# A change to a kernel

A Trainium2 kernel in raw Bass. Each change is traced through the code before it is run; then its result is given, and at the end why.

## The inputs

From the reference program:

~~~python
kernel_name = 'mk_seq_postln_d2_jaxref_r8_32e182'
~~~

The reference program's inputs, by name, type and shape:

~~~text
L0_attn_x: float32 [4, 1024, 128]
L0_attn_qkv_w: float32 [128, 384]
L0_attn_qkv_b: float32 [384]
L0_attn_out_w: float32 [128, 128]
L0_attn_out_b: float32 [128]
L0_attn_g_attn: float32 [128]
L0_attn_b_attn: float32 [128]
L0_attn_g1: float32 [128]
L0_attn_b1: float32 [128]
L0_attn_g2: float32 [128]
L0_attn_b2: float32 [128]
L0_attn_w_ctx: float32 [128, 128]
L0_attn_w_x: float32 [128, 128]
L0_attn_b_inl: float32 [128]
L0_attn_ff_w1: float32 [128, 512]
L0_attn_ff_b1: float32 [512]
L0_attn_ff_w2: float32 [512, 128]
L0_attn_ff_b2: float32 [128]
L0_ffn_weight: float32 [128, 128]
L0_ffn_disha: float32 [64, 128]
L1_attn_Wqkv: float32 [128, 384]
L1_attn_bqkv: float32 [384]
L1_attn_Wout: float32 [128, 128]
L1_attn_bout: float32 [128]
L1_ffn_W1: float32 [128, 512]
L1_ffn_b1: float32 [512]
L1_ffn_W2: float32 [512, 128]
L1_ffn_b2: float32 [128]
~~~

## The kernel

This version passes the check below. Parts that the changes do not touch are left out, as marked.

~~~python
import concourse.bass as bass
from concourse import mybir
from collections import namedtuple
from contextlib import ExitStack
F32 = mybir.dt.float32
BF16 = mybir.dt.bfloat16
ALU = mybir.AluOpType
ACT = mybir.ActivationFunctionType
AX_X = mybir.AxisListType.X
P = 128
B, SEQ, D = 4, 1024, 128
H, HD = 16, 8
FF = 512
ITERS = 8
DT = 0.1
EPS = 1e-5
TOK = B * SEQ
TILES = TOK // P
BANK = 512
CH = 512
CT = CH // P
QPART = (0, 0, 0, 1, 1, 2)
KPART = (0, 1, 2, 0, 1, 0)
NPROD = len(QPART)
PARTS = 3
MROW = NPROD * HD
ROWS = 64
GH = 4
PAIRS = GH // 2
NG = H // GH
QT = SEQ // P
QH = SEQ // CH
NGRP = B * NG
NPER = NGRP * QH
SCALE = 1.0 / float(HD) ** 0.5
BF16_ONES = 1.0 + 0x3F80 / 2 ** 23
def part_runs(order):
    out = []
    for j, part in enumerate(order):
        if out and part == order[j - 1] + 1:
            out[-1][2] += 1
        else:
            out.append([j, part, 1])
    return out
LOADS = 2 * 16 * (len(part_runs(QPART)) + len(part_runs(KPART)))
W_AT = {}
# ... lines 47 to 51 left out
W_COLS = _at
C_AT = {n: i for i, n in enumerate(
    ("bq0", "bk0", "bo0", "g_attn", "b_attn", "g1", "b1", "g2", "b2", "b_inl", "f0", "f1", "f2", "f3",
     "bq1", "bk1", "h0", "h1", "h2", "h3"))}
R_AT = {n: i for i, n in enumerate(("bv0", "fb2", "bv1", "bo1", "hb2"))}
def pairs_by_width(w):
    return [tuple(range(PAIRS))] if w * PAIRS <= BANK else [(h2,) for h2 in range(PAIRS)]
def max_units(causal):
    out = []
    for qt in range(QT):
        keys = (qt + 1) * P if causal else SEQ
        for n, at in enumerate(range(0, keys, BANK)):
            w = min(BANK, keys - at)
            out += [(qt // CT, pairs, qt, n, at, w) for pairs in pairs_by_width(w)]
    return out
def key_steps(causal):
    return [(qh, kt, max(0, kt * P - qh * CH) if causal else 0) for qh in range(QH) for kt in range(QT)
            if not causal or kt * P < (qh + 1) * CH]
def key_units(steps):
    return [(n, pairs) for n, (_, _, lo) in enumerate(steps) for pairs in pairs_by_width(CH - lo)]
Stage = namedtuple("Stage", "sync gpsimd scalar vector tensor")
def stage_semaphores(nc, ctx, prefix):
    return lambda n: ctx.enter_context(nc.semaphore(f"{prefix}_{n}"))
def load_group(sp, scr, slots, loaded, g):
    b, u = divmod(g, NG)
    for side, order in enumerate((QPART, KPART)):
        for j, part, n in part_runs(order):
            heads = scr[side][part * HD:(part + n) * HD, u * GH:(u + 1) * GH, b * SEQ:(b + 1) * SEQ]\
                .rearrange("d (h two) t -> two d h t", two=2)
            for par in range(2):
                sp.dma_start(slots[side][u][ROWS * par + j * HD:ROWS * par + (j + n) * HD, :, :], heads[par])\
                    .then_inc(loaded[u], 16)
class Units:
    def __init__(self):
        self.max_unit, self.key_unit, self.step, self.step_last = [], [], [], []
        self.m_ends, self.k_ends, self.first_step, self.last_step = [], [], [], []
        self.first_unit, self.masks = [], [0]
        for layer in range(2):
            causal = layer == 0
            steps, units = key_steps(causal), max_units(causal)
            kunits = key_units(steps)
            assert len(kunits) == len(units)
            for g in range(layer * NGRP, (layer + 1) * NGRP):
                u0, s0 = len(self.max_unit), len(self.step)
                self.first_unit.append(u0)
                for qh in range(QH):
                    self.m_ends.append(u0 + max(k for k, x in enumerate(units) if x[0] == qh) + 1)
                    self.k_ends.append(u0 + max(k for k, x in enumerate(kunits) if steps[x[0]][0] == qh) + 1)
                    mine = [s0 + n for n, s in enumerate(steps) if s[0] == qh]
                    self.first_step.append(mine[0])
                    self.last_step.append(mine[-1])
                self.max_unit += [(g,) + x + (causal,) for x in units]
                self.key_unit += [(g, s0 + n, pairs) for n, pairs in kunits]
                for n, (qh, kt, lo) in enumerate(steps):
                    cut = causal and kt * P >= qh * CH
                    self.step.append((g, qh, kt, lo, cut))
                    self.step_last.append(u0 + max(k for k, x in enumerate(kunits) if x[0] == n))
                    self.masks.append(self.masks[-1] + cut)
        self.end = [len(self.max_unit) // 1 if layer else self.first_unit[NGRP] for layer in range(2)]
        self.steps_end = [self.last_step[NPER - 1] + 1, len(self.step)]
    def order(self, layer):
        start = self.end[0] if layer else 0
        qs = range(layer * NPER, (layer + 1) * NPER)
        ks = [start] + [self.k_ends[q] for q in qs]
        longest = max(e - s for s, e in zip(ks, ks[1:QH + 1]))
        ahead = longest + 10
        out = []
        for i in range(start, self.end[layer]):
            out += [(i, ("key", i)), (i - ahead, ("max", i))]
        for m in range(self.first_step[qs[0]], self.steps_end[layer]):
            last = self.step_last[m]
            if m == 0 or self.step_last[m - 1] == last - 1:
                out.append((last + 2, ("weigh", m, 0, 1)))
            else:
                out += [(last + 2, ("weigh", m, 0, 2)), (last + 3, ("weigh", m, 1, 2))]
        for q in qs:
            out += [(self.m_ends[q] - ahead, ("split", q)), (self.m_ends[q] - 1 - ahead + 4, ("turn_max", q)),
                    (self.k_ends[q] + 3, ("evacuate", q)), (self.k_ends[q] + 4, ("turn_out", q))]
        kinds = ("split", "key", "max", "weigh", "evacuate", "turn_max", "turn_out")
        return [(t - start, e) for t, e in sorted(out, key=lambda x: (x[0], kinds.index(x[1][0]), x[1][1:]))]
def attention(nc, ctx, all_units, place, scr, scr_m, slots, loaded, handed, v_tm, attn_tm, ident, mask2, id2, ident_bf,
              halved, pT, ps):
    PRING, MCOLS = 4, GH * CT
    u = all_units
    def sb(n, shape, dt):
        return ctx.enter_context(nc.sbuf_tensor(f"l_{n}", shape, dt))
    sem = stage_semaphores(nc, ctx, "l")
    Qs, Ks = slots
    vs = [sb(f"vs{i}", [P, QT, GH, 32], F32) for i in range(2)]
    negp = [sb(f"negp{i}", [P, GH, CT, 2], F32) for i in range(2)]
    negm = [sb(f"negm{i}", [P, GH, CT], F32) for i in range(2)]
    rest = sb("rest", [P, MCOLS], F32)
    parts = [sb(f"parts{i}", [P, 3, MCOLS], BF16) for i in range(2)]
    msp = [sb(f"msp{i}", [3 * MCOLS, P], BF16) for i in range(2)]
    outT = sb("outT", [P, CH], F32)
    rc = sb("rc", [P, CT, GH], F32)
    pv_ps = [ps[:, (6 + i) * BANK:(7 + i) * BANK] for i in range(2)]
    def slot(entry):
        n = place.slot[entry]
        return ps[:, 2 * n * BANK:(2 * n + 2) * BANK].rearrange("p (two c) -> p two c", two=2)
    max_rows = [sem(f"max_rows{i}") for i in range(4)]
    (scored, reduced, masked, evacuated, out_turned, recips, max_split, split_part,
     max_turned, max_copied, max_stored, v_clear, v_ready, cleared, joined) = (sem(n) for n in (
         "scored reduced masked evacuated out_turned recips max_split split_part "
         "max_turned max_copied max_stored v_clear v_ready cleared joined").split())
    keyed, exped, weighed, normed = handed.keyed, handed.exped, handed.weighed, handed.normed
    def load(sp, g):
        layer, at = divmod(g, NGRP)
        if at % NG == 0:
            sp.wait_ge(handed.written[layer][at // NG], 32)
        load_group(sp, scr[layer], slots, loaded[layer], at)
    def sync(sp, entry):
        if entry[0] == "load":
            if entry[1] == 0:
                sp.wait_ge(handed.ones_set, NG)
            elif entry[1] == NGRP:
                sp.wait_ge(keyed, u.end[0])
            load(sp, entry[1])
        elif entry[0] == "key":
            g = u.key_unit[entry[1]][0]
            if entry[1] == u.first_unit[g] and g % NGRP + 3 < NGRP:
                if g % NGRP:
                    sp.wait_ge(keyed, u.first_unit[g] + 1)
                elif g:
                    sp.wait_ge(keyed, u.end[0])
                load(sp, g + 3)
        elif entry[0] == "turn_max":
            q = entry[1]
            g, qh = divmod(q, QH)
            layer, at = divmod(q, NPER)
            sp.wait_ge(max_copied, q + 1)
            sp.dma_start(scr_m[layer][at, :, :], msp[q % 2][:, :]).then_inc(max_stored, 16)
            sp.wait_ge(max_stored, 16 * (q + 1))
            mine = scr_m[layer][at, :, :].rearrange("(s h two t) c -> two s h t c", s=3, two=2, t=CT)
            for par in range(2):
                dst = Qs[g % NG][ROWS * par + MROW:ROWS * par + MROW + 3, :, qh * CH:(qh + 1) * CH]
                sp.dma_start(dst.rearrange("p h (t c) -> p h t c", c=P), mine[par]).then_inc(max_rows[q % 4], 16)
    def clear_values(pool):
        for i in range(2):
            pool.memset(vs[i][:, :, :, :], 0.0).then_inc(v_clear, 1)
        pool.wait_ge(v_clear, 2)
        for i in range(2):
            pool.memset(vs[i][:, :, :, HD:HD + 1], 1.0).then_inc(v_clear, 1)
        pool.wait_ge(v_clear, 4)
    def values(pool, g):
        layer, at = divmod(g, NGRP)
        b, n = divmod(at, NG)
        pool.wait_ge(handed.v_made[layer], b + 1)
        if g >= 2:
            pool.wait_ge(weighed, u.last_step[QH * (g - 2) + QH - 1] + 1)
        pool.tensor_copy(vs[g % 2][:, :, :, 0:HD],
                         v_tm[:, b * QT:(b + 1) * QT, n * GH * HD:(n + 1) * GH * HD]
                         .rearrange("p t (h d) -> p t h d", d=HD)).then_inc(v_ready, 1)
    def gpsimd(pool, entry):
        if entry[0] == "load":
            if entry[1] % NGRP == 0:
                values(pool, entry[1])
        elif entry[0] == "split":
            q = entry[1]
            flat, to = negm[q % 2].rearrange("p h t -> p (h t)"), parts[q % 2]
            pool.wait_ge(joined, q + 1)
            if q >= 2:
                pool.wait_ge(max_turned, q - 1)
            pool.tensor_copy(to[:, 0, :], flat).then_inc(split_part, 1)
            pool.wait_ge(split_part, 3 * q + 1)
            pool.tensor_tensor(rest[:, :], flat, to[:, 0, :], ALU.subtract).then_inc(split_part, 1)
            pool.wait_ge(split_part, 3 * q + 2)
            pool.tensor_copy(to[:, 1, :], rest[:, :]).then_inc(split_part, 1)
            pool.wait_ge(split_part, 3 * q + 3)
            pool.tensor_tensor(to[:, 2, :], rest[:, :], to[:, 1, :], ALU.subtract).then_inc(max_split, 1)
        elif entry[0] == "key":
            g, m, _ = u.key_unit[entry[1]]
            _, _, _, lo, cut = u.step[m]
            if entry[1] == u.first_unit[g] + 4 and (g + 1) % NGRP:
                values(pool, g + 1)
            if cut and u.step_last[m] == entry[1]:
                pool.wait_ge(exped, u.step_last[m] + 1)
                blk = pT[m % PRING][:, :, lo:lo + P]
                pool.affine_select(out=blk, in_=blk, compare_op=ALU.is_ge, fill=0.0, base=0,
                                   pattern=[[0, GH], [1, P]], channel_multiplier=-1).then_inc(masked, 1)
    def scalar(act, entry):
        if entry[0] == "key":
            g, m, pairs = u.key_unit[entry[1]]
            lo, layer = u.step[m][3], g // NGRP
            if entry[1] == u.first_unit[layer * NGRP]:
                act.wait_ge(handed.written[layer][1], 32)
                act.wait_ge(handed.written[layer][2], 32)
                act.wait_ge(handed.v_mm[layer], 3)
            act.wait_ge(keyed, entry[1] + 1)
            if m >= PRING:
                act.wait_ge(weighed, m - PRING + 1)
            src = slot(entry)[:, :, 0:len(pairs) * (CH - lo)].rearrange("p two (h c) -> p two h c", h=len(pairs))
            dst = pT[m % PRING].rearrange("p (h two) c -> p two h c", two=2)[:, :, pairs[0]:pairs[-1] + 1, lo:CH]
            act.activation(dst, src, ACT.Exp, scale=SCALE).then_inc(exped, 1)
        elif entry[0] == "evacuate":
            q = entry[1]
            act.wait_ge(weighed, u.last_step[q] + 1)
            if q:
                act.wait_ge(out_turned, q)
            act.activation(outT[:, :], pv_ps[q % 2], ACT.Copy).then_inc(evacuated, 1)
        elif entry[0] == "turn_max":
            q = entry[1]
            act.wait_ge(max_turned, q + 1)
            if q >= 2:
                act.wait_ge(max_stored, 16 * (q - 1))
            src = slot(entry)[0:3 * MCOLS, 0, 0:P // 2].bitcast(BF16)
            act.activation(msp[q % 2][:, :], src, ACT.Copy).then_inc(max_copied, 1)
    def clear_maxima(dve):
        dve.memset(negp[0][:, :, :, 1], 3.0e38).then_inc(cleared, 1)
        dve.memset(negp[1][:, :, :, 1], 3.0e38).then_inc(cleared, 1)
        dve.wait_ge(cleared, 2)
    def vector(dve, entry):
        if entry[0] == "max":
            g, qh, pairs, qt, part, at, w, _ = u.max_unit[entry[1]]
            q = g * QH + qh
            dve.wait_ge(scored, entry[1] + 1)
            src = slot(entry)[:, :, 0:len(pairs) * w].rearrange("p two (h k) -> p two h k", h=len(pairs))
            dst = negp[q % 2].rearrange("p (h two) t n -> p two h t n", two=2)[
                :, :, pairs[0]:pairs[-1] + 1, qt - qh * CT, part]
            dve.tensor_reduce(dst, src, AX_X, ALU.max, negate=True).then_inc(reduced, 1)
            if entry[1] + 1 == u.m_ends[q]:
                dve.wait_ge(reduced, u.m_ends[q])
                if q >= 2:
                    dve.wait_ge(max_split, q - 1)
                dve.tensor_tensor(negm[q % 2][:, :, :], negp[q % 2][:, :, :, 0], negp[q % 2][:, :, :, 1], ALU.min)\
                    .then_inc(joined, 1)
        elif entry[0] == "turn_out":
            q = entry[1]
            layer, at = divmod(q // QH, NGRP)
            qh = q % QH
            b, n = divmod(at, NG)
            if n == 0 and qh == 0:
                dve.wait_ge(handed.parted[layer][0], b + 1)
            src = slot(entry)[:, 0, :].rearrange("p (t h c) -> p t h c", t=CT, h=GH)
            dve.wait_ge(out_turned, q + 1)
            if q:
                dve.wait_ge(normed, q)
            dve.reciprocal(rc[:, :, :], src[:, :, :, HD]).then_inc(recips, 1)
            dve.wait_ge(recips, q + 1)
            dst = attn_tm[:, b * QT + qh * CT:b * QT + (qh + 1) * CT, n * GH * HD:(n + 1) * GH * HD]
            dve.tensor_tensor(dst.rearrange("p t (h d) -> p t h d", d=HD), src[:, :, :, 0:HD],
                              rc[:, :, :].unsqueeze(3).to_broadcast([P, CT, GH, HD]), ALU.mult)\
                .then_inc(normed, 1)
    def slot_free(pe, entry):
        if place.before[entry] is None:
            return
        kind, i = place.before[entry]
        if kind == "max":
            pe.wait_ge(reduced, i + 1)
        elif kind == "key":
            pe.wait_ge(exped, i + 1)
        elif kind == "turn_max":
            pe.wait_ge(max_copied, i + 1)
        elif kind == "turn_out":
            pe.wait_ge(normed, i + 1)
        elif kind == "first":
            pe.wait_ge(handed.v_made[0], i + 1)
        elif kind == "mid":
            pe.wait_ge(handed.v_made[1], i + 1)
        else:
            pe.wait_ge(handed.out_made, i + 1)
    def tensor(pe, entry):
        if entry[0] == "max":
            g, qh, pairs, qt, part, at, w, causal = u.max_unit[entry[1]]
            s = g % NG
            if entry[1] == u.first_unit[g]:
                pe.wait_ge(loaded[g // NGRP][s], LOADS * (g % NGRP // NG + 1))
            if entry[1] == 0:
                pe.wait_ge(halved, 8 * 16)
            slot_free(pe, entry)
            to = slot(entry)
            for i, h2 in enumerate(pairs):
                outs = [to[:, par, i * w:(i + 1) * w] for par in range(2)]
                for par in range(2):
                    r = ROWS * par
                    last = pe.matmul(outs[par], Qs[s][r:r + MROW, h2, qt * P:(qt + 1) * P],
                                     Ks[s][r:r + MROW, h2, at:at + w], start=True, stop=True)
                if causal and at + w == (qt + 1) * P:
                    for j in range(2):
                        for par in range(2):
                            r = ROWS * par
                            last = pe.matmul(outs[par][:, w - P:w], id2[r:r + ROWS, j, :], mask2[r:r + ROWS, j, :],
                                             start=False, stop=True, skip_group_check=True)
            last.then_inc(scored, 1)
        elif entry[0] == "key":
            g, m, pairs = u.key_unit[entry[1]]
            _, qh, kt, lo, _ = u.step[m]
            s, w = g % NG, CH - lo
            q = g * QH + qh
            if m == u.first_step[q] and pairs[0] == 0:
                pe.wait_ge(max_rows[q % 4], 32 * (q // 4 + 1))
            slot_free(pe, entry)
            to = slot(entry)
            for i, h2 in enumerate(pairs):
                for par in range(2):
                    r = ROWS * par
                    last = pe.matmul(to[:, par, i * w:(i + 1) * w], Ks[s][r:r + MROW + 3, h2, kt * P:(kt + 1) * P],
                                     Qs[s][r:r + MROW + 3, h2, qh * CH + lo:(qh + 1) * CH], start=True, stop=True)
            last.then_inc(keyed, 1)
        elif entry[0] == "weigh":
            _, m, piece, of = entry
            g, qh, kt, lo, cut = u.step[m]
            q = g * QH + qh
            if piece == 0:
                if cut:
                    pe.wait_ge(masked, u.masks[m + 1])
                else:
                    pe.wait_ge(exped, u.step_last[m] + 1)
                if m == u.first_step[g * QH]:
                    pe.wait_ge(v_ready, g + 1)
                if m == u.first_step[q]:
                    if q % NPER < 2:
                        pe.wait_ge(handed.v_made[g // NGRP], B)
                    if q >= 2:
                        pe.wait_ge(evacuated, q - 1)
            wide = (CH - lo) // of
            a = lo + piece * wide
            for h in range(GH):
                last = pe.matmul(pv_ps[q % 2][32 * h:32 * h + 32, a:a + wide], vs[g % 2][:, kt, h, :],
                                 pT[m % PRING][:, h, a:a + wide], start=m == u.first_step[q] and piece == 0,
                                 stop=True, skip_group_check=True)
            if piece == of - 1:
                last.then_inc(weighed, 1)
        elif entry[0] == "turn_max":
            q = entry[1]
            slot_free(pe, entry)
            pe.wait_ge(max_split, q + 1)
            to = slot(entry)[0:3 * MCOLS, 0, 0:P // 2].bitcast(BF16)
            pe.transpose(to, parts[q % 2].rearrange("p s c -> p (s c)"), ident_bf).then_inc(max_turned, 1)
        elif entry[0] == "turn_out":
            q = entry[1]
            slot_free(pe, entry)
            pe.wait_ge(evacuated, q + 1)
            to = slot(entry)[:, 0, :]
            for t in range(CT):
                last = pe.transpose(to[:, t * P:(t + 1) * P], outT[:, t * P:(t + 1) * P], ident)
            last.then_inc(out_turned, 1)
    def bank_free(pe, what):
        slot_free(pe, what)
    return Stage(sync, gpsimd, scalar, vector, tensor), clear_values, clear_maxima, bank_free, evacuated, v_ready
class Norms:
    STATS = {("first", "norm"): 0, ("mid", "turn_out"): 1, ("mid", "turn_xs"): 2, ("mid", ("down", 3)): 3,
             ("mid", "lin"): 4, ("last", "norm5"): 5, ("last", "norm6"): 6}
    SCALES = {("first", "scale"): 0, ("mid", "scale1"): 1, ("mid", "scale2"): 2, ("mid", "scale3"): 3,
              ("mid", "scale4"): 4, ("last", "scale5"): 5, ("last", "scale6"): 6}
    def __init__(self, ctx, nc, consts, order):
        sem = stage_semaphores(nc, ctx, "n")
        self.eps, self.neg_half, self.zero = consts
        self.stats_in, self.mean_var, self.eps_added, self.rooted, self.shifted, self.scaled, self.scaled_too = (
            sem(n) for n in ("stats_in", "mean_var", "eps_added", "rooted", "shifted", "scaled", "scaled_too"))
        def count(table):
            mine = [(table[e[0], e[1]], e[2]) for e in order if len(e) == 3 and (e[0], e[1]) in table]
            return {x: n + 1 for n, x in enumerate(mine)}
        self.stats_no, self.scale_no = count(self.STATS), count(self.SCALES)
        self.root_no = self.scale_no
class RowNorm:
    def __init__(self, ctx, nc, norms, which):
        def sb(n, shape):
            return ctx.enter_context(nc.sbuf_tensor(f"n{which}_{n}", shape, F32))
        self.norms, self.which = norms, which
        self.bst, self.mv = sb("bst", [P, B, QT, 6]), sb("mv", [P, B, QT, 2])
        self.ve, self.minus = sb("ve", [P, B, QT]), sb("minus", [P, B, QT])
        self.rs, self.shift = sb("rs", [P, B, QT]), sb("shift", [P, B, QT])
    def halves(self):
        return [(half, range(half * QT // 2, (half + 1) * QT // 2)) for half in range(2)]
    def stats(self, dve, b, src):
        at = 2 * self.norms.stats_no[self.which, b] - 1
        for half, tiles in self.halves():
            for t in tiles:
                last = dve.bn_stats(self.bst[:, b, t, :], src[:, t * P:(t + 1) * P])
            last.then_inc(self.norms.stats_in, 1)
            dve.wait_ge(self.norms.stats_in, at + half)
            for t in tiles:
                last = dve.bn_aggr(self.mv[:, b, t, :], self.bst[:, b, t, :])
            last.then_inc(self.norms.mean_var, 1)
# ... lines 427 to 445 left out
    def scale(self, act, b, src, dst):
        at = 2 * self.norms.root_no[self.which, b] - 1
        act.wait_ge(self.norms.shifted, (at + 1) // 2)
        for t in self.halves()[0][1]:
            last = act.activation(dst[:, t * P:(t + 1) * P], src[:, t * P:(t + 1) * P], ACT.Identity,
                                  bias=self.shift[:, b, t:t + 1], scale=self.rs[:, b, t:t + 1])
        last.then_inc(self.norms.scaled, 1)
    def scale_rest(self, dve, b, src, dst):
        dve.wait_ge(self.norms.rooted, 2 * self.norms.root_no[self.which, b])
        for t in self.halves()[1][1]:
            last = dve.tensor_scalar(dst[:, t * P:(t + 1) * P], src[:, t * P:(t + 1) * P], self.mv[:, b, t, 0:1],
                                     self.rs[:, b, t:t + 1], ALU.subtract, ALU.mult)
        last.then_inc(self.norms.scaled_too, 1)
    def wait_scaled(self, eng, b):
        eng.wait_ge(self.norms.scaled, self.norms.scale_no[self.which, b])
        eng.wait_ge(self.norms.scaled_too, self.norms.scale_no[self.which, b])
def turn_batch(pe, bank, src, ident):
    for t in range(QT):
        last = pe.transpose(bank[:, t * P:(t + 1) * P], src[:, t * P:(t + 1) * P], ident)
    return last
def batch_mm(pe, bank, weight, src, start=True):
    for i in range(QH):
        last = pe.matmul(bank[:, i * CH:(i + 1) * CH], weight, src[:, i * CH:(i + 1) * CH], start=start, stop=True,
                         skip_group_check=not start)
    return last
def batch_tokens_out(pe, bank, src, weight):
    for t in range(QT):
        last = pe.matmul(bank[:, t * P:(t + 1) * P], src[:, t * P:(t + 1) * P], weight, start=True, stop=True)
    return last
BETA = (1.0 - DT) ** 0.5
def rows(t):
    return t.rearrange("p (t f) -> p t f", f=P)
def batch_of(t, b):
    return t[:, b * QT:(b + 1) * QT, :].rearrange("p t f -> p (t f)")
def parts_of(work):
    return work[:, 0:3, :].rearrange("p a t -> p (a t)").bitcast(BF16).rearrange("p (s j t) -> p s j t", s=2, j=PARTS)
FIRST_STEPS = ["norm", "scale", "turn", "q", "k", "v"]
def first_stage(nc, ctx, W, C, R, scr, work, bank, handed, x_in, x_tm, v_tm, attn_tm, ident, norms, small_in, w_first_in):
# ... lines 484 to 494 left out
    def sync(sp, name, b):
        if name in ("k", "v"):
            s = "kv".index(name)
            sp.wait_ge(s_parted[s], b + 1)
            dst = scr[s][:, :, b * SEQ:(b + 1) * SEQ]
            sp.dma_start(dst.rearrange("(j d) h t -> (d h) j t", d=HD), parts[b][:, s, :, :]).then_inc(written[b], 16)
    def gpsimd(pool, name, b):
        if name == "scale":
            ln.root(pool, b)
    def scalar(act, name, b):
# ... lines 505 to 514 left out
        elif name == "k":
            act.wait_ge(s_rest[0], b + 1)
            act.activation(parts[b][:, 0, 1, :], r1q[b], ACT.Copy).then_inc(s_second[0], 1)
            act.wait_ge(s_mm[1], b + 1)
            act.activation(parts[b][:, 1, 0, :], bank[b], ACT.Identity, bias=C("bk0")).then_inc(s_first[1], 1)
        elif name == "v":
            act.wait_ge(s_rest[1], b + 1)
            act.activation(parts[b][:, 1, 1, :], r1k[b], ACT.Copy).then_inc(s_second[1], 1)
    def vector(dve, name, b):
        def left(s):
            dve.wait_ge(s_first[s], b + 1)
            dve.scalar_tensor_tensor(out=rest[s][b], in0=bank[b], scalar=C(("bq0", "bk0")[s]), in1=parts[b][:, s, 0, :],
                                     op0=ALU.add, op1=ALU.subtract).then_inc(s_rest[s], 1)
        def third(s):
            dve.wait_ge(s_second[s], b + 1)
            dve.tensor_tensor(parts[b][:, s, 2, :], rest[s][b], parts[b][:, s, 1, :], ALU.subtract)\
                .then_inc(s_parted[s], 1)
# ... lines 532 to 543 left out
        elif name == "v":
            third(1)
            dve.wait_ge(v_mm, b + 1)
            dve.wait_ge(s_parted[1], b + 1)
            dve.tensor_tensor(rows(v[b]), rows(bank[b]), R("bv0").unsqueeze(1).to_broadcast([P, QT, P]), ALU.add)\
                .then_inc(v_made, 1)
    def tensor(pe, name, b):
# ... lines 551 to 553 left out
        elif name in ("q", "k"):
# ... lines 555 to 566 left out
MID_STEPS = (["turn_attn", "out", "turn_out", "scale1", "turn1", "ctx"] + [("scan", k) for k in range(ITERS)]
             + ["turn_xs", "scale2", "turn2"] + [("up", j) for j in range(4)] + [("down", i) for i in range(4)]
             + ["scale3", "turn3", "lin", "scale4", "turn4", "q", "k", "v"])
def middle_stage(nc, ctx, W, C, R, scr, work, bank, bank_free, handed, v_copied, steps_before, x_tm, v_tm, attn_tm, ident,
# ... lines 571 to 576 left out
    cT = cx = hT = yT = [work[b][:, 3, :] for b in range(B)]
    attn = x1 = x3 = r1q = [batch_of(attn_tm, b) for b in range(B)]
    xx = r1k = [batch_of(v_tm, b) for b in range(B)]
    xs_tm = [batch_of(x_tm, b) for b in range(B)]
# ... lines 581 to 594 left out
    def sync(sp, name, b):
        if name == "v":
            for s in range(2):
                sp.wait_ge(s_parted[s], b + 1)
                dst = scr[s][:, :, b * SEQ:(b + 1) * SEQ]
                sp.dma_start(dst.rearrange("(j d) h t -> (d h) j t", d=HD), parts[b][:, s, :, :])\
                    .then_inc(written[b], 16)
    def gpsimd(pool, name, b):
        if name == "turn_attn":
            pool.wait_ge(v_copied, (b + 1) * NG)
            pool.tensor_tensor(rows(xx[b]), rows(xs_tm[b]), R("fb2").unsqueeze(1).to_broadcast([P, QT, P]),
                               ALU.add).then_inc(xb_ready, 1)
        elif name == "scale1":
# ... lines 608 to 617 left out
    def scalar(act, name, b):
        if name == "turn_attn":
# ... lines 620 to 623 left out
            act.wait_ge(at_turned, b + 1)
            act.activation(aT[b], bank[b], ACT.Copy).then_inc(aT_ready, 1)
        elif name == "out":
            act.wait_ge(c_mm, b + 1)
# ... lines 628 to 633 left out
        elif name == "ctx":
            act.wait_ge(ctx_mm, b + 1)
            act.activation(cx[b], bank[b], ACT.Copy).then_inc(cx_ready, 1)
        elif name[0] == "scan":
            k = name[1]
# ... lines 639 to 642 left out
            if k < ITERS - 1:
                act.wait_ge(tanhed[b % 2], ITERS * (b // 2) + k + 1)
                act.activation(bank[b], cx[b], ACT.Copy).then_inc(refilled[b % 2], 1)
        elif name == "scale2":
            ln2.scale(act, b, x1[b], n_tm[b])
# ... lines 648 to 658 left out
        elif name == "turn3":
            act.wait_ge(y1_turned, b + 1)
            act.activation(yT[b], bank[b], ACT.Copy).then_inc(y1T_ready, 1)
        elif name == "scale4":
            act.wait_ge(xb_ready, b + 1)
            ln4.scale(act, b, bank[b], xs_tm[b])
        elif name == "turn4":
            act.wait_ge(y2_turned, b + 1)
            act.activation(yT[b], bank[b], ACT.Copy).then_inc(y2T_ready, 1)
        elif name in ("q", "k"):
            s = "qk".index(name)
            act.wait_ge(s_mm[s], b + 1)
            act.activation(parts[b][:, s, 0, :], bank[b], ACT.Identity, bias=C(f"b{name}1")).then_inc(s_first[s], 1)
            act.wait_ge(s_rest[s], b + 1)
            act.activation(parts[b][:, s, 1, :], (r1q, r1k)[s][b], ACT.Copy).then_inc(s_second[s], 1)
    def vector(dve, name, b):
        if name == "turn_out":
            dve.wait_ge(c_turned, b + 1)
            dve.tensor_tensor(x1[b], bank[b], xs_tm[b], ALU.add).then_inc(x1_ready, 1)
# ... lines 678 to 718 left out
        elif name in ("q", "k"):
# ... lines 720 to 729 left out
        elif name == "v":
            dve.wait_ge(v_mm, b + 1)
            dve.wait_ge(s_parted[1], b + 1)
            dve.tensor_tensor(rows(r1k[b]), rows(bank[b]), R("bv1").unsqueeze(1).to_broadcast([P, QT, P]), ALU.add)\
                .then_inc(v_made, 1)
    def tensor(pe, name, b):
        if name == "turn_attn":
# ... lines 737 to 739 left out
            bank_free(pe, ("mid", b))
            turn_batch(pe, bank[b], attn[b], ident).then_inc(at_turned, 1)
        elif name == "out":
            pe.wait_ge(aT_ready, b + 1)
            batch_mm(pe, bank[b], W("o0"), aT[b]).then_inc(c_mm, 1)
        elif name == "turn_out":
            pe.wait_ge(cT_ready, b + 1)
            turn_batch(pe, bank[b], cT[b], ident).then_inc(c_turned, 1)
# ... lines 748 to 795 left out
        elif name in ("q", "k"):
# ... lines 797 to 806 left out
LAST_STEPS = (["turn_attn", "out", "norm5", "scale5", "turn5"] + [("up", j) for j in range(4)]
              + [("down", i) for i in range(4)] + ["norm6", "scale6"])
def last_stage(nc, ctx, W, C, R, out, work, bank, bank_free, handed, steps_before, ln4, y2_turned, x_tm, attn_tm, ident,
# ... lines 810 to 813 left out
    hT = y4 = [work[b][:, 2, :] for b in range(B)]
    attn = [batch_of(attn_tm, b) for b in range(B)]
    xb = x1 = yb = x4 = [batch_of(x_tm, b) for b in range(B)]
    hh = [[aT[b], y3[b], work[b][:, 3, :], attn[b]] for b in range(B)]
    ln5, ln6 = (RowNorm(ctx, nc, norms, i) for i in (5, 6))
    at_turned, aT_ready, o_mm, xb_ready, x1_ready, yb_ready, y3_turned, hT_ready, d_mm = (
# ... lines 820 to 822 left out
    def sync(sp, name, b):
        if name == "scale6":
            ln6.wait_scaled(sp, b)
            sp.dma_start(out[b, :, :].rearrange("(n p) d -> p n d", p=P), rows(y4[b])).then_inc(stored, 16)
            if b == B - 1:
                sp.wait_ge(stored, 16 * B)
    def gpsimd(pool, name, b):
        if name == "turn_attn":
            ln4.wait_scaled(pool, b)
            pool.wait_ge(y2_turned, b + 1)
            pool.tensor_tensor(rows(xb[b]), rows(xb[b]), R("bo1").unsqueeze(1).to_broadcast([P, QT, P]), ALU.add)\
                .then_inc(xb_ready, 1)
        elif name == "scale5":
            ln5.root(pool, b)
            ln5.wait_scaled(pool, b)
            pool.tensor_tensor(rows(yb[b]), rows(y3[b]), R("hb2").unsqueeze(1).to_broadcast([P, QT, P]), ALU.add)\
                .then_inc(yb_ready, 1)
        elif name == "scale6":
            ln6.root(pool, b)
    def scalar(act, name, b):
        if name == "turn_attn":
# ... lines 844 to 847 left out
            act.wait_ge(at_turned, b + 1)
            act.activation(aT[b], bank[b], ACT.Copy).then_inc(aT_ready, 1)
        elif name == "scale5":
            ln5.scale(act, b, x1[b], y3[b])
        elif name == "scale6":
            ln6.scale(act, b, x4[b], y4[b])
        elif name == "turn5":
            act.wait_ge(y3_turned, b + 1)
            act.activation(hT[b], bank[b], ACT.Copy).then_inc(hT_ready, 1)
        elif name[0] == "up":
            j = name[1]
            act.wait_ge(f_mm[j], b + 1)
            if j == 1:
                act.wait_ge(yb_ready, b + 1)
            act.activation(hh[b][j], bank[b], ACT.Relu, bias=C(f"h{j}")).then_inc(relued[j], 1)
    def vector(dve, name, b):
        if name == "norm5":
            dve.wait_ge(o_mm, b + 1)
            dve.wait_ge(xb_ready, b + 1)
            dve.tensor_tensor(x1[b], bank[b], xb[b], ALU.add).then_inc(x1_ready, 1)
            dve.wait_ge(x1_ready, b + 1)
            ln5.stats(dve, b, x1[b])
        elif name == "scale5":
            ln5.scale_rest(dve, b, x1[b], y3[b])
        elif name == "scale6":
            ln6.scale_rest(dve, b, x4[b], y4[b])
        elif name == "norm6":
            dve.wait_ge(d_mm, b + 1)
            dve.wait_ge(yb_ready, b + 1)
            dve.tensor_tensor(x4[b], bank[b], yb[b], ALU.add).then_inc(handed.out_made, 1)
            dve.wait_ge(handed.out_made, b + 1)
            ln6.stats(dve, b, x4[b])
    def tensor(pe, name, b):
        if name == "turn_attn":
            pe.wait_ge(handed.normed, NPER + (b + 1) * NG * QH)
            bank_free(pe, ("last", b))
            turn_batch(pe, bank[b], attn[b], ident).then_inc(at_turned, 1)
        elif name == "out":
            pe.wait_ge(aT_ready, b + 1)
            batch_tokens_out(pe, bank[b], aT[b], W("o1")).then_inc(o_mm, 1)
        elif name == "turn5":
            ln5.wait_scaled(pe, b)
            turn_batch(pe, bank[b], y3[b], ident).then_inc(y3_turned, 1)
        elif name[0] == "up":
            j = name[1]
            if j == 0:
                pe.wait_ge(hT_ready, b + 1)
            else:
                pe.wait_ge(relued[j - 1], b + 1)
            batch_mm(pe, bank[b], W("g1")[:, j * P:(j + 1) * P], hT[b]).then_inc(f_mm[j], 1)
        elif name[0] == "down":
            pe.wait_ge(relued[3], b + 1)
            for t in (2 * name[1], 2 * name[1] + 1):
                for j in range(4):
                    last = pe.matmul(bank[b][:, t * P:(t + 1) * P], hh[b][j][:, t * P:(t + 1) * P],
                                     W("g2")[:, j * P:(j + 1) * P], start=j == 0, stop=j == 3)
            if name[1] == 3:
                last.then_inc(d_mm, 1)
    return Stage(sync, gpsimd, scalar, vector, tensor)
SHARED = (1, 2)
RING = 3
LEAD = 24
PACE = 3
MID_AT = (0, 8, 13, 18)
LAST_AT = (0, 8, 10, 12)
class Program:
    def __init__(self, units):
        out = [(b + i, 0, -b, ("first", name, b)) for i, name in enumerate(FIRST_STEPS) for b in range(B)]
        at = len(FIRST_STEPS) + B
        out += [(len(FIRST_STEPS) - 1, 1, 0, ("load", 0)), (at - 0.9, 1, 0, ("load", 1)), (at - 0.8, 1, 0, ("load", 2))]
        attn = [units.order(layer) for layer in range(2)]
        at -= attn[0][0][0]
        out += [(at + tick, 1, n, entry) for n, (tick, entry) in enumerate(attn[0])]
        end = at + units.end[0]
        def batches(stage, steps, offsets, end):
            for b, off in enumerate(offsets):
                for i, name in enumerate(steps):
                    s = off + i
                    t = end - LEAD + PACE * s if PACE * s < LEAD else end + 10 + s
                    out.append((t, 2, b, (stage, name, b)))
            return end + 10
        mid = batches("mid", MID_STEPS, MID_AT, end)
        free = mid + MID_AT[0] + len(MID_STEPS)
        done = mid + MID_AT[-1] + len(MID_STEPS)
        out += [(free - 0.5, 1, n, ("load", NGRP + n)) for n in range(NG - 1)]
        first_key = done + 1.5
        out += [(first_key + (tick if tick > 0 else tick / 2), 1, n, entry) for n, (tick, entry) in enumerate(attn[1])]
        end = first_key + units.end[1] - units.end[0]
        batches("last", LAST_STEPS, LAST_AT, end)
        self.order = [x[-1] for x in sorted(out, key=lambda x: x[:3])]
        self.slot, self.before = {}, {}
        held, had, at = {}, [None] * (RING + 1), 0
        ends = {"first": FIRST_STEPS[-1], "mid": MID_STEPS[-1], "last": LAST_STEPS[-1]}
        for entry in self.order:
            if entry[0] in ends:
                stage, name, b = entry
                if b not in held:
                    held[b] = stage
                    self.before[stage, b] = had[b]
                if name == ends[stage]:
                    had[b] = (held.pop(b), b)
            elif entry[0] in ("key", "max", "turn_max", "turn_out"):
                at = next(s for s in ((at + n) % RING for n in range(1, RING + 1)) if s not in held)
                self.slot[entry], self.before[entry] = at, had[at]
                had[at] = entry
Handed = namedtuple("Handed", "keyed exped weighed normed out_made wx_ready lin_ready ones_set w_in written v_mm v_made parted")
def two_layer_kernel(nc, x, w_pack, c_pack, r_pack, out):
    scr = [nc.dram_tensor(f"scr_{n}", [PARTS * HD, H, TOK], BF16, kind="Internal").ap() for n in ("q0", "k0", "q1", "k1")]
    scr_m = [nc.dram_tensor(f"scr_m{i}", [NPER, 3 * GH * CT, P], BF16, kind="Internal").ap() for i in range(2)]
    with ExitStack() as ctx:
        def sb(n, shape, dt=F32):
            return ctx.enter_context(nc.sbuf_tensor(n, shape, dt))
        def sem(n):
            return ctx.enter_context(nc.semaphore(n))
        def words(t):
            return t.rearrange("p h t -> p (h t)").bitcast(F32)
        x_tm = sb("x_tm", [P, TILES, D])
        v_tm = sb("v_tm", [P, TILES, D])
        attn_tm = sb("attn_tm", [P, TILES, D])
        w_sb = sb("w_sb", [P, W_COLS])
        c_sb = sb("c_sb", [P, len(C_AT)])
        r_sb = sb("r_sb", [P, len(R_AT), D])
        slots = [[sb(f"{side}s{u}", [P, PAIRS, SEQ], BF16) for u in range(NG)] for side in "QK"]
        wx = sb("wx", [P, ITERS - 1, D])
        w_lin = sb("w_lin", [P, D])
        ident = sb("ident", [P, P])
        ident_bf = sb("ident_bf", [P, P], BF16)
        mask_neg = sb("mask_neg", [P, P], BF16)
        mask2, id2 = sb("mask2", [P, 2, P], BF16), sb("id2", [P, 2, P], BF16)
        consts = [sb(n, [P, QT]) for n in ("eps", "neg_half", "zero")]
        def W(n):
            at, width = W_AT[n]
            return w_sb[:, at:at + width]
        def C(n):
            return c_sb[:, C_AT[n]:C_AT[n] + 1]
        def R(n):
            return r_sb[:, R_AT[n], :]
        own = sb("own", [P, 2, 4, SEQ])
        shared = sb("shared", [P, 2, 4, SEQ])
        work = [own[:, 0], shared[:, 0], shared[:, 1], own[:, 1]]
        pT = [shared[:, i // 2, 2 * (i % 2):2 * (i % 2) + 2, :].rearrange("p a (h c) -> p (a h) c", c=CH)
              for i in range(GH)]
        ps = ctx.enter_context(nc.psum_tensor("ps", [P, 8 * BANK], F32))
        bank = [ps[:, 2 * b * BANK:2 * (b + 1) * BANK] for b in range(B)]
        w_first_in, w_in, small_in, blank, cut_out, id_ready, halved, consts_set, lin_added = (sem(n) for n in (
            "w_first_in w_in small_in blank cut_out id_ready halved consts_set lin_added").split())
        x_in = [sem(f"x_in{b}") for b in range(B)]
        loaded = [[sem(f"loaded{layer}_{u}") for u in range(NG)] for layer in range(2)]
        handed = Handed(*(sem(n) for n in "keyed exped weighed normed out_made wx_ready lin_ready ones_set".split()), w_in,
                        [[sem(f"written{layer}_{b}") for b in range(B)] for layer in range(2)],
                        [sem(f"v_mm{layer}") for layer in range(2)], [sem(f"v_made{layer}") for layer in range(2)],
                        [[sem(f"{s}_parted{layer}") for s in "qk"] for layer in range(2)])
        W_FIRST = 3 * D
        units = Units()
        program = Program(units)
        norms = Norms(ctx, nc, consts, program.order)
        wx_of = [W("x")] + [wx[:, k, :] for k in range(ITERS - 1)]
        first = first_stage(nc, ctx, W, C, R, scr[0:2], work, bank, handed, x_in, x_tm, v_tm, attn_tm, ident[:, :], norms,
                            small_in, w_first_in)
        attn, clear_values, clear_maxima, bank_free, evacuated, v_copied = attention(
            nc, ctx, units, program, (scr[0:2], scr[2:4]), scr_m, slots, loaded, handed, v_tm, attn_tm, ident[:, :],
            mask2, id2, ident_bf[:, :], halved, pT, ps)
        def free_for(of):
            def free(pe, what):
                if what[1] == RING:
                    pe.wait_ge(evacuated, of * NPER)
                else:
                    bank_free(pe, what)
            return free
        mid, ln4, y2_turned = middle_stage(
            nc, ctx, W, C, R, scr[2:4], work, bank, free_for(1), handed, v_copied, units.steps_end[0], x_tm, v_tm,
            attn_tm, ident[:, :], norms, wx_of, w_lin[:, :])
        last = last_stage(nc, ctx, W, C, R, out, work, bank, free_for(2), handed, units.steps_end[1], ln4, y2_turned, x_tm,
                          attn_tm, ident[:, :], norms)
        stages = {"first": first, "mid": mid, "last": last}
        with nc.Block() as block:
            @block.sync
            def _(sp):
# ... lines 1026 to 1036 left out
                for entry in program.order:
                    if entry[0] in stages:
                        stages[entry[0]].sync(sp, *entry[1:])
                    else:
                        attn.sync(sp, entry)
            @block.scalar
            def _(act):
                act.dma_start(w_sb[:, 0:W_FIRST], w_pack[:, 0:W_FIRST]).then_inc(w_first_in, 16)
                act.dma_start(c_sb[:, :], c_pack).then_inc(small_in, 16)
                act.dma_start(r_sb[:, :, :], r_pack.unsqueeze(0).to_broadcast([P, len(R_AT), D]))\
                    .then_inc(small_in, 16)
                for entry in program.order:
                    if entry[0] in stages:
                        stages[entry[0]].scalar(act, *entry[1:])
                    else:
                        attn.scalar(act, entry)
            @block.gpsimd
            def _(pool):
# ... lines 1055 to 1065 left out
                for entry in program.order:
# ... lines 1067 to 1076 left out
                    else:
                        attn.gpsimd(pool, entry)
            @block.vector
            def _(dve):
                for u in range(NG):
                    dve.memset(words(slots[1][u][:, :, :]), BF16_ONES).then_inc(handed.ones_set, 1)
                dve.wait_ge(cut_out, 1)
                dve.tensor_copy(ident_bf[:, :], ident[:, :]).then_inc(id_ready, 1)
                clear_maxima(dve)
                for entry in program.order:
                    if entry[0] in stages:
                        stages[entry[0]].vector(dve, *entry[1:])
                    else:
                        attn.vector(dve, entry)
            @block.tensor
            def _(pe):
                pe.wait_ge(cut_out, 2)
                pe.wait_ge(id_ready, 1)
                for entry in program.order:
                    if entry[0] in stages:
                        stages[entry[0]].tensor(pe, *entry[1:])
                    else:
                        attn.tensor(pe, entry)
def kernel(**inputs):
    import numpy as np
# ... lines 1102 to 1105 left out
    def by_dim(w):
        return w.reshape(w.shape[:-1] + (H, HD)).swapaxes(-1, -2).reshape(w.shape)
    def parts0(w):
        q, k, v = (w[..., n * D:(n + 1) * D] for n in range(3))
        return by_dim(q), by_dim(k), v
    def parts1(w):
        w = w.reshape(w.shape[:-1] + (H, 3, HD))
        q, k, v = (w[..., n, :].reshape(w.shape[:-3] + (D,)) for n in range(3))
        return by_dim(q), by_dim(k), v
    def by_rows(w):
        return w.reshape(4, P, D).transpose(1, 0, 2).reshape(P, 4 * D)
# ... lines 1117 to 1130 left out
    for name, v in (("x", a["L0_attn_x"]), ("w_pack", w_pack), ("c_pack", c_pack), ("r_pack", r_pack)):
        v = np.ascontiguousarray(v)
        arrays[f"in_{name}"] = v
        args.append(nc.dram_tensor(f"in_{name}", v.shape, mb.dt.from_np(v.dtype), kind="ExternalInput").ap())
    args.append(nc.dram_tensor("out_0", (B, SEQ, D), mb.dt.float32, kind="ExternalOutput").ap())
# ... lines 1136 to 1139 left out
~~~

## The check

Each version is built for the chip and then run in the instruction-level simulator with its race detector on. The run must end, and the outputs must be finite and agree with the reference within bounds. A version can fail by a data race, a semaphore race, a deadlock, NaN or inf, wrong values, a read of memory that it has not written, or a refusal by the build. The simulator fills memory that was never written with NaN and refuses most reads of bytes that still belong to an earlier tile. The race detector takes semaphore waits and drains, with what follows from them, as order. Queue order serves between TensorE's matmuls and transposes, except in the row-tile case below; on another engine it does not order a compute instruction's write after an earlier compute instruction's read, whatever the distance. It also counts as data races, when nothing orders them, two engines on one PSUM bank and 32-partition quadrant, reads included; two matmuls from different row tiles of one tiling mode into one bank and quadrant; and two Pool instructions in which different Q7 cores both read or both write the same 16 partitions, the cores being counted from each operand's start partition. A wait on an engine's compute instruction covers its earlier compute instructions. Most reads of SBUF or PSUM bytes last written under another tensor's name are refused, padding included.

## Change 1, to the kernel above

~~~diff
--- before.py
+++ after.py
@@ -908,7 +908,7 @@
 RING = 3
 LEAD = 24
 PACE = 3
-MID_AT = (0, 8, 13, 18)
+MID_AT = (0, 8, 10, 12)
 LAST_AT = (0, 8, 10, 12)
 class Program:
     def __init__(self, units):
@@ -930,7 +930,7 @@
         free = mid + MID_AT[0] + len(MID_STEPS)
         done = mid + MID_AT[-1] + len(MID_STEPS)
         out += [(free - 0.5, 1, n, ("load", NGRP + n)) for n in range(NG - 1)]
-        first_key = done + 1.5
+        first_key = max(done, free + 2 - attn[1][0][0] / 2) + 1.5
         out += [(first_key + (tick if tick > 0 else tick / 2), 1, n, entry) for n, (tick, entry) in enumerate(attn[1])]
         end = first_key + units.end[1] - units.end[0]
         batches("last", LAST_STEPS, LAST_AT, end)
~~~

### Trace

1. Hunk 1: `MID_AT` goes from (0, 8, 13, 18) to (0, 8, 10, 12). It moves mid batches 2 and 3 earlier in `program.order`, so it alters the issue order, the `held` intervals of PSUM slots 2 and 3, and the order in which mid steps use semaphores indexed `[b % 2]`. Hunk 2: `first_key` becomes a max of `done` and a term from `free` and the first tick of `attn[1]`. It places the layer 1 attention entries and their ring slots.

2. Numbers for hunk 2. `MID_STEPS` holds 6 + 8 + 3 + 4 + 4 + 8 = 33 steps. `free` = mid + 33, and `done` = mid + 12 + 33 = mid + 45 (mid + 51 before). Layer 1 is not causal: a step has w = 512, so `pairs_by_width` gives two units, and 8 key tiles give 16 units per half. `longest` = 16, `ahead` = 26, first tick -26. The new term is 33 + 2 + 13 = 48, so `first_key` = mid + 49.5, and the first max sits at mid + 36.5.

3. Is a ring slot free for that first max? `next(...)` needs one of slots 0 to 2 outside `held`. Batch 0's "v" is at mid + 32, so slot 0 is released. Batches 1 and 2 end at mid + 40 and mid + 42. The loads come at mid + 32.5, four ticks ahead of the max, and wait for `handed.written[layer][at // NG]` at 32, which batch 0's "v" on sync issues at mid + 32. The order holds, and `next` finds slot 0.

4. Do batches 2 and 3 take slots too early from layer 0? Their first steps are at s = 10 and 12, hence end + 20 and end + 22. Layer 0's tail, "turn_out", is at `k_ends` + 4, about end + 4. Batch 2's first use goes through `bank_free`, which waits on `place.before`; batch 3 waits for `evacuated` at `NPER`. All of those increments are issued earlier.

5. Norm counters: `Norms.count` numbers (stage, batch) from `program.order` itself, so `stats_no` and `scale_no` follow the new interleaving. Per-batch counts such as `cx_ready` at b + 1 need batches in increasing order within a step; offsets 0, 8, 10, 12 keep that.

6. Some counts that rest on more than batch order are in the scan: `act.wait_ge(tanhed[b % 2], ITERS * (b // 2) + k + 1)`, followed by the copy that increments `refilled[b % 2]`. Batches 0 and 2 share index 0, batches 1 and 3 share index 1. The count for batch 3 starts at 8 + k + 1, which assumes all 8 increments of batch 1 come first. Does that still hold?

7. Scan steps are at offset + 6 to offset + 13. Before: batch 0 at 6..13, batch 1 at 14..21, batch 2 at 19..26, batch 3 at 24..31. Pair 0/2 is disjoint and pair 1/3 is disjoint. After: batch 0 at 6..13, batch 2 at 16..23, still disjoint. Batch 1 stays at 14..21, but batch 3 is at 18..25. The pair overlaps at s = 18..21.

8. ScalarE by hand. At s = 14 batch 1, k = 0 waits for `tanhed[1]` >= 1; at s = 17, k = 3 waits for 4. At s = 18 the sort key puts b = 1 first: k = 4 waits for 5, and refills. Then batch 3, k = 0 waits for 8 + 0 + 1 = 9.

9. Which increments can reach 9? Lines 639 to 642, which likely hold the tanh activation, and the tensor and vector scan branches are left out. If ScalarE issues the tanh, only 5 from batch 1 and 1 from batch 3 precede the wait: 6 of 9. Batch 1's k = 5 tanh lies behind the wait on the same in-order queue. If another engine incremented `tanhed`, batch 1's k = 5 could still add one, giving 7. Its k = 6 would need the refill after k = 5, which ScalarE has not issued. Batch 3's k = 1 needs the very refill being held. 9 is unreachable either way.

10. Could something trip earlier? Any hidden scan wait with the same formula would likewise ask for 9 too soon and block. The shared `refilled[1]` comes from ScalarE alone, in one queue, and ScalarE stops before batch 3's first refill. No earlier conflicting access shows in the printed lines.

11. Weighing: the `first_key` arithmetic and the slots close. The overlapping scans of batches 1 and 3 on one counter fail on every schedule, with ScalarE waiting for 9 while at most 7 can arrive, and the other engines then stall behind it. The forecast is a deadlock.

Verdict before the run: it deadlocks (chance of passing: 4 in 100).

### Result

The version deadlocked.

~~~text
DeadlockException: Deadlock detected!
simulate(): machine quiescent with 13 timeline(s) still parked — deadlock:
  Core 0: ACT waits for PE, PE waits for ACT.
  Core 0: ACT is stuck at I-2276 (Activation, kernel.py:642): m_z_ready1 (Sem207) is 7 and must be >= 9. PE I-14210 (Matmult, kernel.py:468) would add 1, but comes 2 instructions after I-14208, where PE is stuck; 8 more instructions would add to it.
  Core 0: PE is stuck at I-14208 (EventSemaphore, just before kernel.py:468): m_refilled1 (Sem211) is 5 and must be >= 8. ACT I-2278 (Activation, kernel.py:645) would add 1, but comes 1 instruction after I-2276, where ACT is stuck; 8 more instructions would add to it.
  Core 0: PL is stuck at I-5057 (
~~~

## Trying a fix

Steps 7 to 10 found it; the hidden wait is ACT's m_z_ready1: 7 of 9, behind which the refill at line 645 stays, so PE sees m_refilled1 at 5 of 8. Batch 3 must start at 16, since the semaphores' definitions are unprinted. The PL line is cut.

~~~diff
--- before.py
+++ after.py
@@ -909,5 +909,5 @@
 LEAD = 24
 PACE = 3
-MID_AT = (0, 8, 10, 12)
+MID_AT = (0, 8, 10, 16)
 LAST_AT = (0, 8, 10, 12)
 class Program:
~~~

Batch 1 scans at s = 14 to 21 and batch 3 at 22 to 29; batches 0 and 2 stay disjoint. Both later batches still start earlier than at 13 and 18. `done` becomes mid + 49, so `first_key` is mid + 50.5 and the first max mid + 37.5, after slot 0 is released. The risk is an unprinted resource shared by batches 1 and 2, now two steps apart, or by a pair at distance 8. Chance of passing: 88 in 100.

The patched version passed the check.

The run bears out that separated scans remove the deadlock. "Batch 3 must start at 16" is too strong: 18 passed too, and by the counts 15 would do, since batch 1's k = 7 and batch 3's k = 0 would then share s = 21, where the sort key puts batch 1 first (15 was not run). The patch cures the fault and gives up four of batch 3's six ticks; batch 2 keeps its three. Semaphores per batch would be another place, but their definitions are left out. The patched version was not run on a chip.

## Why change 1 failed

The deciding rule comes from the code's counts and in-order issue: a target that starts at `ITERS * (b // 2)` assumes that the earlier batch of the same `b % 2` has finished its eight scan steps. In the issue order, the last scan step of the earlier batch must therefore come before the first of the later one; offsets 8 apart ensure that. The two stuck waits are in left-out lines, but their targets fit: 9 is eight steps of batch 1 plus one, and 8 is its seven refills plus one. Before the change the gaps were 13 and 10. A chip would hang too: the Trainium skill on hangs names an unsatisfiable set of semaphore waits as a cause (not run).

The trace in hindsight. The forecast was right, and step 7 decided it. The blocking wait was named one instruction too late: steps 8 and 9 have ScalarE held at the `tanhed` wait, while ACT is stuck before that, at the activation of line 642. Step 9's "6 of 9" counts batch 3's k = 0 tanh, which never ran; if ACT issues the tanh, as is likely, `tanhed` stands at 5. Step 10's open doubt, that a hidden wait "would likewise ask for 9 too soon and block", is settled as true. Steps 8 to 10 rested on left-out scan lines.

To carry over. When a schedule offset moves pipelined batches closer, list the semaphores that batches share with cumulative targets, such as those indexed by `b % 2`. Check that, on each in-order queue that waits or increments, the earlier batch's last step on such a semaphore still comes before the later batch's first, or count that each target can still be reached and that its own increment is then in the count.
